# A change to a kernel

A Trainium2 kernel in raw Bass for eight cores. Each change is traced through the code before it is run; then its result is given, and at the end why.

## The inputs

From the reference program:

~~~python
kernel_name = 'mk_macaron_d1_jaxref_1024_c2f859'
def setup_inputs(seed: int = 0):
    np.random.seed(seed)
    _w = jnp.asarray
    def _L0_attn_setup():
        import jax, jax.numpy as jnp
        import numpy as np
        D_MODEL = 1024
        key = jax.random.key(seed)
        kx, kq, kk, kv = jax.random.split(key, 4)
        B, T, D = (4, 2048, D_MODEL)
        bound = np.sqrt(6.0 / D) / np.sqrt(3.0)
        x = jax.random.normal(kx, (B, T, D), dtype=jnp.float32)
        w_q = jax.random.uniform(kq, (D, D), jnp.float32, -bound, bound)
        w_k = jax.random.uniform(kk, (D, D), jnp.float32, -bound, bound)
        w_v = jax.random.uniform(kv, (D, D), jnp.float32, -bound, bound)
        return {'x': x, 'w_q': w_q, 'w_k': w_k, 'w_v': w_v}
    _L0_attn_in = _L0_attn_setup()
    def _L0_ffn_setup():
        import jax, jax.numpy as jnp
        import numpy as np
        EPS = 1e-05
        def _quantize(W):
            gamma = jnp.mean(jnp.abs(W))
            return jnp.clip(jnp.round(W / (gamma + EPS)), -1.0, 1.0)
        key = jax.random.key(seed)
        k_x, k_w1, k_b1, k_w2, k_b2 = jax.random.split(key, 5)
        n_embd = 1024
        d_ff = 4 * n_embd
        B, S = (4, 4096)
        bound1 = 1.0 / np.sqrt(n_embd)
        bound2 = 1.0 / np.sqrt(d_ff)
        x = jax.random.normal(k_x, (B, S, n_embd), dtype=jnp.float32)
        W1 = jax.random.uniform(k_w1, (d_ff, n_embd), jnp.float32, -bound1, bound1)
        b1 = jax.random.uniform(k_b1, (d_ff,), jnp.float32, -bound1, bound1)
        W2 = jax.random.uniform(k_w2, (n_embd, d_ff), jnp.float32, -bound2, bound2)
        b2 = jax.random.uniform(k_b2, (n_embd,), jnp.float32, -bound2, bound2)
        return {'x': x, 'W1': W1, 'b1': b1, 'W2': W2, 'b2': b2}
    _L0_ffn_in = _L0_ffn_setup()
    _d = {
        "L0_attn_x": _L0_attn_in["x"],
        "L0_attn_w_q": _L0_attn_in["w_q"],
        "L0_attn_w_k": _L0_attn_in["w_k"],
        "L0_attn_w_v": _L0_attn_in["w_v"],
        "L0_ffn_W1": _L0_ffn_in["W1"],
        "L0_ffn_b1": _L0_ffn_in["b1"],
        "L0_ffn_W2": _L0_ffn_in["W2"],
        "L0_ffn_b2": _L0_ffn_in["b2"],
    }
    _x0 = _d["L0_attn_x"]
    _d["L0_attn_x"] = jax.random.normal(jax.random.fold_in(jax.random.key(seed), 1), (16, 2048, 1024), dtype=_x0.dtype)
    del _x0
    return _d
~~~

## The kernel

This version passes the check below. Parts that the changes do not touch are left out, as marked.

~~~python
import numpy as np
import ml_dtypes
from contextlib import ExitStack
import concourse.bass as bass
import concourse.mybir as mybir
from concourse.bass_utils import run_bass_kernel_spmd
F32 = mybir.dt.float32
BF16 = mybir.dt.bfloat16
F16 = mybir.dt.float16
FP8 = mybir.dt.float8e4
ALU = mybir.AluOpType
ACTF = mybir.ActivationFunctionType
AX = mybir.AxisListType.X
D = 1024
DC = D // 128
T = 2048
NSEQ = 2
F = 4096
FC = F // 128
FS = F // 512
UT = 4
# ... lines 22 to 39 left out
    QUERIES + "S0 A2 V1 B1 S1 V2 A3 V3 B2 S2 V4 V5 B3 S3 V6 T0 V7 T1 R0 O0 T2 O1 T3 O2 X0 O3",
    QUERIES + "S0 A2 V1 B1 V2 S1 V3 A3 V4 B2 S2 V5 V6 B3 S3 T0 V7 T1 R0 O0 T2 O1 T3 O2 X0 O3",
# ... lines 42 to 49 stand in the diff
BANK = {"A11": ("A", (0, 2)), "S1": ("Y", (0, 1)), "A12": ("A", (1, 3)), "S2": ("A", (0, 2)),
        "S3": ("A", (0, 2)), "A22": ("A", (0, 2)), "S4": ("Y", (0, 1))}
# ... lines 52 to 54 left out
SEQ = [("P1", 0), ("P2", 0), ("P2", 1), ("P6", 0), ("P5", 0), ("P7", 0)]
for _q in range(1, FS):
    SEQ += [("P1", _q)] + ([("P2", _q + 1)] if _q + 1 < FS else [])
    SEQ += [("P4", _q - 1), ("P6", _q), ("P3", _q - 1), ("P5", _q), ("P7", _q)]
# ... lines 59 to 65 stand in the diff
LN_AT = {}
for _i in range(4):
    _k = BLOCKS.index(("C11", 2 * _i))
# ... lines 69 to 73 left out
class Ring:
# ... lines 75 to 77 left out
    def take(self):
        b = self.p
        self.p = (b + 1) % len(self.c)
        self.c[b] += 1
        return b, self.c[b]
# ... lines 83 to 85 left out
    def skip(self, m):
        for _ in range(m):
            self.take()
# ... lines 89 to 93 left out
def products(A, Y):
    at = {}
# ... lines 96 to 102 left out
def build_program():
# ... lines 104 to 109 left out
    wv = nc.dram_tensor("wv", [2, 128, DC, 512], F32, kind="ExternalInput").ap()
    b1r = nc.dram_tensor("b1r", [128, FC], F32, kind="ExternalInput").ap()
    b2r = nc.dram_tensor("b2r", [128, D], F32, kind="ExternalInput").ap()
    idm = nc.dram_tensor("id128", [128, 128], BF16, kind="ExternalInput").ap()
# ... lines 114 to 120 stand in the diff
    wv_d = nc.dram_tensor("wv_d", [2, 128, DC, 512], BF16, kind="Internal").ap()
    ctx = ExitStack()
# ... lines 123 to 125 left out
    big_bf = big.bitcast(BF16)
    big_h = big.bitcast(F16)
    big_f8 = big.bitcast(FP8)
# ... lines 129 to 140 left out
    V0, K0, AV0, XB0, X1 = 0, 4 * 4096, 8 * 4096, 10 * 4096, 11 * 2048
# ... lines 142 to 145 left out
    def AV_(h, ci, lo, hi):
        o = AV0 + h * 4096 + ci * 512
        return big_bf[:, o + lo:o + hi]
    rg = SB("rg", [128, 20480], FP8)
    rg_h = rg.bitcast(F16)
    tsum = rg_h[:, 0:3072].rearrange("p (k e) -> p k e", k=3)
# ... lines 152 to 157 stand in the diff
    def W2Q_(s):
        return rg[:, 0:8192] if s == 0 else big_f8[:, (12 + s) * 8192:(13 + s) * 8192]
    def W2_(fc, k):
        o = k * 4096 + fc % 8 * 512
# ... lines 162 to 165 left out
    def W2S_(r, fc):
        o = (13 + r) * 8192 + fc * 512
        return big_f8[:, o:o + 512]
    def WV_(c, h, ci):
        if c == 0:
            o = V0 + (1 + h) * 4096
# ... lines 172 to 177 stand in the diff
    def X_(c, i):
        if c % 2 == 0:
# ... lines 180 to 183 left out
    hb_t = hb[:, :].rearrange("p (f t) -> p f t", f=FC)
    def A_(i, j, pair):
        t = 2 * pair + i
        return hb_t[:, j * 16:(j + 1) * 16, t * 128:(t + 1) * 128]
# ... lines 188 to 193 stand in the diff
    def h_(fc, lo, hi):
        return hb[:, fc * 512 + lo:fc * 512 + hi]
# ... lines 196 to 204 left out
    xa = SB("xa", [128, 4096], F16)
    xa_bf = xa.bitcast(BF16)
    XT = (xa, big_h[:, XB0:XB0 + 4096])
# ... lines 208 to 212 left out
    xm = SB("xm", [128, D], BF16)
    xm_h = xm.bitcast(F16)
    ym = SB("ym", [128, D], BF16)
    ym_h = ym.bitcast(F16)
    b2h = SB("b2h", [128, D], F32)
    junk = b2h.bitcast(BF16)
    id_sb = SB("id_sb", [128, 128], BF16)
# ... lines 220 to 236 left out
        return ctx.enter_context(nc.psum_tensor(name, [128, 512], F32))
    pA = [PS(f"pA{i}") for i in range(4)]
# ... lines 239 to 244 stand in the diff
    freeA = [SEM(f"freeA{i}") for i in range(4)]
    fullY = [SEM(f"fullY{i}") for i in range(2)]
    freeY = [SEM(f"freeY{i}") for i in range(2)]
    fullT = [SEM(f"fullT{i}") for i in range(2)]
    freeT = [SEM(f"freeT{i}") for i in range(2)]
    dC = SEM("dC")
# ... lines 251 to 253 left out
    dF = [SEM(f"dF{i}") for i in range(21)]
    dW1 = [[SEM(f"dW1{i}_{g}") for g in range(4)] for i in range(2)]
# ... lines 256 to 263 stand in the diff
    v_h = SEM("v_h")
    dS1 = [SEM(f"dS1{i}") for i in range(3)]
    dGQ = SEM("dGQ")
    dGK = [SEM(f"dGK{i}") for i in range(2)]
    dT = [SEM(f"dT{i}") for i in range(2)]
    dGV = SEM("dGV")
    dB = SEM("dB")
    dTB = SEM("dTB")
    dW2 = [SEM(f"dW2{i}") for i in range(3)]
    g_t = SEM("g_t")
# ... lines 274 to 279 left out
    s_q = SEM("s_q")
# ... lines 281 to 284 left out
    v_xm = SEM("v_xm")
# ... lines 286 to 294 left out
    def ln_index():
        at, n = {}, 0
        at["LN1", 0] = n
        n += UT
        for kind, c in ORDER:
# ... lines 300 to 315 left out
    LN = ln_index()
    def steps(c):
        text = STEPS[place(c)] if c + 1 < NU else LAST
        return [(w[0], int(w[1])) for w in text.split()]
    def next_norm(c):
# ... lines 321 to 365 stand in the diff
            for j in range(16):
                if j == 6:
# ... lines 368 to 373 left out
            for j in range(16):
                e.wait_ge(s_q, j + 1)
                if j % 4:
                    load_w2(k, SLOT[k])
# ... lines 378 to 391 stand in the diff
                                in_=W2B_(j, k, piece)).then_inc(dB, 16)
# ... lines 393 to 399 stand in the diff
            if n >= len(ENTRIES):
                return
            what, k = ENTRIES[n]
            s = 13 + n % 3
            if what == "P":
                e.dma_start(out=big_f8[:, s * 8192:(s + 1) * 8192], in_=w2s[k]).then_inc(dW2[n % 3], 16)
            else:
# ... lines 407 to 425 stand in the diff
                return
            at = products(A, Y)
            norm = hooks(kind, c)
            for name, q in SEQ:
                n = pass_of(kind, c) * FS + q + 2
                if name in PIECE_END:
                    b, u = at[name, q]
# ... lines 433 to 438 stand in the diff
            which, cc = next_norm(c)
            for kind, n in steps(c):
                if kind == "Q":
                    A.take()
# ... lines 443 to 487 left out
        for kind, c in ORDER:
            if kind == "AT":
                attention(c)
            else:
# ... lines 492 to 508 stand in the diff
            return ps[:, 0:w].rearrange("p (b i) -> p b i", i=32)
        def gamma(mat):
            b, u = open_bank(Y, freeY)
# ... lines 512 to 518 left out
        def product_a():
            e.wait_ge(dGQ, 16)
            state["a"] = []
            for n in range(16):
# ... lines 523 to 528 stand in the diff
                                 start=(dc == 0), stop=(dc == DC - 1))
# ... lines 530 to 536 stand in the diff
                    e.wait_ge(s_q, fc // 2 + 1)
                w = W1S_(fc // 4 % 3, fc // 2 % 2)
                b, u = open_bank(A, freeA)
                for ci in range(DC):
# ... lines 541 to 543 left out
                m.then_inc(fullA[b], 1)
                if fc == FC - 3:
                    gamma(1)
        def product1(name, q, at, kind, c):
            b, u = at[name, q]
            n = pass_of(kind, c) * FS + q
            free, full, ps = (freeY, fullY, pY) if name in ("P5", "P3") else (freeA, fullA, pA)
            x, need = {"P1": (xt_(kind, 0, 0), 0), "P2": (xt_(kind, 0, 1), 0), "P6": (ts_(1), 2),
                       "P5": (ts_(0), 1), "P7": (xt_(kind, 1, 0), 3), "P3": (xt_(kind, 1, 1), 0),
                       "P4": (ts_(2), 4)}[name]
# ... lines 554 to 560 stand in the diff
                for ci in range(4):
                    o = W1_AT[name] * 1024 + ci * 256 + s * 128
                    m = e.matmul(ps[b][:, s * 256:(s + 1) * 256].rearrange("p (b i) -> p b i", i=32),
                                 W1P_(n % 2)[:, o:o + 128], x[:, :, ci, :],
# ... lines 565 to 567 left out
        def ffn1(kind, c):
# ... lines 569 to 571 left out
            at = products(A, Y)
            transposed("LN1" if kind == "FA" else "LN3", c)
            for name, q in SEQ:
                if name == "F":
                    for p in (FS // 2 - 2, FS // 2 - 1):
                        b, u = at["P4", p]
                        e.wait_ge(freeA[b], u)
                    e.wait_ge(v_h, 3 * FS * pass_of(kind, c) + H_HALF)
# ... lines 580 to 582 left out
        def h_ready(fc):
            if fc >= FC - 4:
                e.wait_ge(freeA[fc % 4], state["h"][fc % 4])
        def ffn2(kind, c):
            if kind == "FA" and c == 0:
                state["h"] = [A.used(b) for b in range(4)]
                banks = []
                for i in range(UT):
                    ring, free, full, ps = ((A, freeA, fullA, pA), (A, freeA, fullA, pA),
# ... lines 592 to 595 left out
                order = [(fc, i) for fc in range(FC // 2) for i in range(UT)]
                order += [(fc, i) for i in range(UT) for fc in range(FC // 2, FC)]
                for fc, i in order:
                    if fc % 2 == 0 and i == 0:
                        e.wait_ge(s_q, 16 + fc // 2 + 1)
                    if i == 0:
                        h_ready(fc)
                    for dh in range(2):
                        ps, full = banks[2 * i + dh]
                        m = e.matmul(ps[:], h_(fc, i * 128, (i + 1) * 128),
                                     W2_(fc, dh),
# ... lines 607 to 612 stand in the diff
                    if (q, pair) != (0, 0):
                        product2(kind, c, q, pair)
            state["ff2"] += 1
        def product2(kind, c, q, pair):
            name = PRODUCTS[q]
            m0 = state["ff2"]
            sums = {"S1": (1, 2), "S3": (3, 4), "S2": (5, 6), "S4": (7, 8)}
            ring, free, full, ps = {"A": (A, freeA, fullA, pA), "Y": (Y, freeY, fullY, pY)}[BANK[name][0]]
# ... lines 621 to 626 left out
            if name in sums:
                e.wait_ge(v_s, 8 * m0 + sums[name][pair])
# ... lines 629 to 638 left out
        def attention(c):
# ... lines 640 to 643 left out
            def queries(co):
                if co % 4 == 0 and c == 0:
                    for b, u in state["a"][co // 4 * DC + 4:(co // 4 + 1) * DC]:
                        e.wait_ge(freeA[b], u)
# ... lines 648 to 651 left out
                m.then_inc(fullA[b], 1)
                exp_at["Q", co] = (b, u)
            def scores(i):
                for ch in range(p + 1):
# ... lines 656 to 658 left out
                    for ci in range(DC):
                        if i == 0 and ch == 0:
                            qb, qu = exp_at["Q", ci]
                            e.wait_ge(freeA[qb], qu)
# ... lines 663 to 667 left out
                    m.then_inc(fullA[b], 1)
# ... lines 669 to 681 left out
            def p_transposes(i):
                nj = p * 4 + i + 1
                for j0 in range(0, nj, 8):
                    b, u = open_bank(R, freeT)
                    for j in range(j0, min(j0 + 8, nj)):
                        if j % 4 == 0:
                            eb, eu = exp_at[i, j // 4]
                            e.wait_ge(freeA[eb], eu)
                        m = e.transpose(pTb[b][:, (j - j0) * 128:(j - j0 + 1) * 128],
                                        P_(i, j * 128, (j + 1) * 128), id_sb[:])
                    m.then_inc(fullT[b], 1)
                    pt_at[i, j0 // 8] = (b, u)
            def outputs(i):
                nj = p * 4 + i + 1
                ring, free, full, ps = ((A, freeA, fullA, pA), (Y, freeY, fullY, pY))[i % 2]
# ... lines 697 to 701 left out
                for j in range(nj):
                    if j % 8 == 0:
                        tb, tu = pt_at[i, j // 8]
                        e.wait_ge(freeT[tb], tu)
                    for dh, b in ((0, b0), (1, b1)):
                        m = e.matmul(ps[b][:], PT_(i, j * 128, (j + 1) * 128),
# ... lines 708 to 714 stand in the diff
                elif kind == "S":
                    scores(n)
                elif kind == "V":
                    values(n)
                elif kind == "T":
                    p_transposes(n)
# ... lines 721 to 726 stand in the diff
                attention(c)
# ... lines 728 to 732 left out
    def vector_prog(e):
        A, Y, R = Ring(4), Ring(2), Ring(2)
        state = {"ff2": 0, "y_of": {}, "thr": 0, "cm": 0, "rows": 0, "b2": 0}
        def stats_first(which, c, i):
# ... lines 737 to 743 left out
            if n >= 4:
                e.wait_ge(v_xm, n - 3)
# ... lines 746 to 753 left out
        def stats(which, c, i):
            stats_first(which, c, i)
            stats_second(which, c, i)
        def norm(which, c, i):
            scaled(which, c, i)
# ... lines 759 to 783 stand in the diff
            e.tensor_tensor(ts_(1), xt_(kind, 1, 1), ts_(0), ALU.subtract).then_inc(v_t, 1)
            e.tensor_tensor(xt_(kind, 1, 0), xt_(kind, 1, 1), xt_(kind, 1, 0), ALU.subtract).then_inc(v_t, 1)
            e.wait_ge(v_t, n + 2)
            e.tensor_tensor(ts_(2), xt_(kind, 0, 1), ts_(1), ALU.subtract).then_inc(v_t, 1)
        def key_tiles(c):
            wait_turned(e, "LN2", c)
            keys = big_bf[:, K0:K0 + DC * T].rearrange("p (c t) -> p c t", c=DC)
            for i in range(UT):
                o = place(c) * 512 + i * 128
# ... lines 793 to 798 stand in the diff
            e.reduce_sum(gs[:, mat:mat + 1], pY[b][:, 0:16], axis=AX).then_inc(freeY[b], 1)
            e.wait_ge(freeY[b], u)
            e.tensor_scalar(gm[:, mat:mat + 1], gs[:, mat:mat + 1], 1.0 / (D * F), EPS_Q,
                            ALU.mult, ALU.add).then_inc(v_thr, 1)
# ... lines 803 to 805 left out
        def rounded(mat, j):
            e.tensor_scalar(w_slot(mat, j), w_slot(mat, j), inv[:, mat:mat + 1], MAGIC,
                            ALU.mult, ALU.add).then_inc(v_rnd, 1)
        def sum_abs(k):
            sem, count = w_sem(1, k)
            e.wait_ge(sem, count)
            e.reduce_sum(gp[:, 1, k:k + 1], w_slot(1, k), axis=AX, apply_absolute_value=True
                         ).then_inc(v_abs, 1)
        def ffn1(kind, c):
# ... lines 815 to 820 left out
            if kind == "FA" and c == 0:
                for j in range(3):
                    rounded(0, j)
                for fc in range(FC):
# ... lines 825 to 832 left out
                    e.wait_ge(fullA[b], u)
                    e.tensor_scalar(h_(fc, 0, 512), pA[b][:], b1_sb[:, fc:fc + 1], 0.0, ALU.add, ALU.max
                                    ).then_inc(freeA[b], 1)
# ... lines 836 to 841 left out
            at = products(A, Y)
            done = 3 * FS * pass_of(kind, c)
            def block(name, q, extra, f_half, t_half, ready):
                nonlocal done
                b, u = at[name, q]
                free, full, ps = (freeY, fullY, pY) if name in ("P5", "P3") else (freeA, fullA, pA)
                e.wait_ge(full[b], u)
                xb, xu = at[ready, q]
                e.wait_ge(freeA[xb], xu)
# ... lines 851 to 868 left out
        def ffn2(kind, c):
            if kind == "FA" and c == 0:
                for j in range(2, 16):
                    rounded(1, j)
                for i in range(UT):
                    ring, free, full, ps = ((A, freeA, fullA, pA), (A, freeA, fullA, pA),
# ... lines 875 to 877 left out
                    for dh in range(2):
                        b, u = ring.take()
                        e.wait_ge(full[b], u)
                        xt = X_(c, i)[:, dh * 512:(dh + 1) * 512]
# ... lines 882 to 889 stand in the diff
            last = {}
            def add(name, pair):
                i, k = BLOCK[name]
                ring, free, full, ps = {"A": (A, freeA, fullA, pA), "Y": (Y, freeY, fullY, pY)}[BANK[name][0]]
# ... lines 894 to 898 left out
                e.wait_ge(full[b], u)
# ... lines 900 to 907 stand in the diff
                e.tensor_tensor(s3[:, pair], A_(1, 0, pair), A_(1, 1, pair), ALU.add).then_inc(v_s, 1)
            for pair in range(2):
                e.wait_ge(v_s, m0 + pair + 1)
                e.tensor_tensor(A_(1, 0, pair), A_(0, 0, pair), A_(1, 0, pair), ALU.subtract).then_inc(v_s, 1)
            for pair in range(2):
                e.wait_ge(g_b2, b2_index(kind, c, 2 * pair + 1))
                add("A11", pair)
                e.wait_ge(v_s, m0 + 4)
                e.tensor_tensor(A_(0, 0, pair), s3[:, pair], A_(0, 0, pair), ALU.subtract).then_inc(v_s, 1)
# ... lines 917 to 922 left out
            for pair in range(2):
                add("A12", pair)
                e.wait_ge(v_s, m0 + 5 + pair)
                e.tensor_tensor(A_(0, 1, pair), A_(0, 1, pair), A_(0, 0, pair), ALU.subtract).then_inc(v_s, 1)
# ... lines 927 to 937 left out
        def attention(c):
# ... lines 939 to 941 left out
            def queries(co):
                b, u = A.take()
                e.wait_ge(fullA[b], u)
                e.tensor_copy(Q_(co, 0, 512), pA[b][:]).then_inc(freeA[b], 1)
            def maxima(i):
# ... lines 947 to 950 left out
                for ch in range(p + 1):
                    b, u = A.take()
                    banks[i, ch] = (b, u)
                    e.wait_ge(fullA[b], u)
# ... lines 955 to 959 left out
            def probabilities(i):
# ... lines 961 to 964 left out
                for j0 in range(0, nj, 8):
                    b, u = R.take()
                    w = min(8, nj - j0) * 128
                    e.wait_ge(fullT[b], u)
                    e.tensor_copy(PT_(i, j0 * 128, j0 * 128 + w), pTb[b][:, 0:w]).then_inc(freeT[b], 1)
            def outputs(i):
                r = c * UT + i
                b, u = banks[i, p]
                e.wait_ge(freeA[b], u)
# ... lines 974 to 979 left out
                ring, free, full, ps = ((A, freeA, fullA, pA), (Y, freeY, fullY, pY))[i % 2]
# ... lines 981 to 991 left out
            for kind, n in steps(c):
# ... lines 993 to 1002 left out
                elif kind == "A":
                    stats(which, cc, n)
                elif kind == "B":
# ... lines 1006 to 1018 stand in the diff
                attention(c)
# ... lines 1020 to 1028 stand in the diff
            if k == "AT" and cc + 1 < NU:
                seq.append(("FA", cc + 1))
            if k == "FA" and cc > 0:
                seq.append(("FB", cc - 1))
        seq.append(("FB", NU - 1))
        return seq.index((kind, c)) * UT + i + 1
    def scalar_prog(e):
        A, Y = Ring(4), Ring(2)
        state = {"abs": 0, "rows": 0}
# ... lines 1038 to 1047 left out
        def sum_abs(mat, j):
            sem, count = w_sem(mat, j)
            e.wait_ge(sem, count)
            if state["abs"] > 0:
                e.wait_ge(s_abs, state["abs"])
            e.activation(junk[:, :], w_slot(mat, j), ACTF.Abs, accum_out=gp[:, mat, j:j + 1]).then_inc(s_abs, 1)
            state["abs"] += 1
        def quantize(mat, j):
            e.wait_ge(v_rnd, 16 * mat + j + 1)
            if mat == 0:
                src = w_slot(mat, j)
                fs = j // 2
# ... lines 1060 to 1067 stand in the diff
                if j >= 4:
                    e.wait_ge(s_q, 16 + j - 3)
            e.activation(dst, src, ACTF.Sign, bias=mag_ap, saturate=False).then_inc(s_q, 1)
        def ffn1(kind, c):
# ... lines 1072 to 1085 left out
            at = products(A, Y)
            def kept(name, q, dst, f_half, func):
                b, u = at[name, q]
                e.wait_ge(fullA[b], u)
                for s in range(2):
                    fc = 4 * q + 2 * f_half + s
# ... lines 1092 to 1098 stand in the diff
                        b, u = at["P2", q - 1]
                        e.wait_ge(freeA[b], u)
# ... lines 1101 to 1115 left out
        def ffn2(kind, c):
            if kind == "FA" and c == 0:
                for j in range(16):
                    quantize(1, j)
# ... lines 1120 to 1127 stand in the diff
            A.more(A_USES)
            Y.more(Y_USES)
        def attention(c):
            p = place(c)
            which, cc = next_norm(c)
            def exponentials(i):
# ... lines 1134 to 1136 left out
                for ch in range(p + 1):
                    b, u = A.take()
                    w = 512 if ch < p else (i + 1) * 128
                    e.activation(P_(i, ch * 512, ch * 512 + w), pA[b][:, 0:w], ACTF.Exp,
                                 bias=negb[:, i:i + 1], accum_out=rs[:, i, ch:ch + 1]
                                 ).then_inc(freeA[b], 1)
# ... lines 1143 to 1146 left out
            for kind, n in steps(c):
# ... lines 1148 to 1153 left out
                elif kind == "O":
                    (A, Y)[n % 2].skip(2)
# ... lines 1156 to 1171 stand in the diff
                            in_=wv_d[h].rearrange("p c d -> p (c d)")).then_inc(dAV[h], 16)
        for dst, src in ((id_sb, idm), (mask_sb, mask), (ones_sb, onesf), (b1_sb, b1r)):
            e.dma_start(out=dst[:], in_=src).then_inc(dC, 16)
# ... lines 1175 to 1180 left out
        for kind, c in ORDER:
# ... lines 1182 to 1188 left out
    def gpsimd_prog(e):
        def add_b2(which, c):
            for i in range(UT):
                e.wait_ge(v_xm, LN[which, c] + i + 1)
# ... lines 1193 to 1240 stand in the diff
                add_b2("LN1", c + 1)
            elif kind == "AT":
                add_b2("LN3", c)
# ... lines 1244 to 1290 left out
~~~

## The check

Each version is built for the chip and then run in the instruction-level simulator with its race detector on. The run must end, and the outputs must be finite and agree with the reference within bounds. A version can fail by a data race, a semaphore race, a deadlock, NaN or inf, wrong values, a read of memory that it has not written, or a refusal by the build. The simulator fills memory that was never written with NaN and refuses most reads of bytes that still belong to an earlier tile. The race detector takes semaphore waits and drains, with what follows from them, as order. Queue order serves between TensorE's matmuls and transposes, except in the row-tile case below; on another engine it does not order a compute instruction's write after an earlier compute instruction's read, whatever the distance. It also counts as data races, when nothing orders them, two engines on one PSUM bank and 32-partition quadrant, reads included; two matmuls from different row tiles of one tiling mode into one bank and quadrant; and two Pool instructions in which different Q7 cores both read or both write the same 16 partitions, the cores being counted from each operand's start partition. A wait on an engine's compute instruction covers its earlier compute instructions. Most reads of SBUF or PSUM bytes last written under another tensor's name are refused, padding included.

## Change 1, to the kernel above

~~~diff
--- before.py
+++ after.py
@@ -42,8 +42,9 @@
 )
 LAST = ("Q0 Q1 Q2 Q3 Q4 Q5 Q6 Q7 V0 S0 V1 V2 S1 V3 V4 S2 V5 V6 S3 T0 V7 T1 "
         "O0 A0 T2 B0 O1 A1 T3 B1 O2 A2 B2 O3 A3 B3 R0 X0")
-SLOT = [13, 14, 15, 12] + list(range(12))
-W1_SLOT = {j: j // 4 * 3 + j % 4 - 1 for j in range(16) if j % 4}
+FREED = [11] + list(range(11))
+SLOT = [13, 14, 15, 12] + FREED
+W1_SLOT = {j: FREED[j // 4 * 3 + j % 4 - 1] for j in range(16) if j % 4}
 MAGIC = 1.5 * 2 ** 23
 DVE_SUMS = (3, 7, 11, 15)
 PRODUCTS = ("A11", "S1", "A12", "S2", "S3", "A22", "S4")
@@ -59,7 +60,6 @@
 SEQ += [("F", 0), ("P4", FS - 1), ("P3", FS - 1)]
 PIECES = (("P1",), ("P2",), ("P6", "P5", "P7"), ("P3", "P4"))
 PIECE_END = {"P1": 0, "P2": 1, "P7": 2, "P3": 3}
-PIECE_AT = (0, 1, 2, 5, 7)
 W1_AT = {"P1": 0, "P2": 1, "P6": 2, "P5": 3, "P7": 4, "P3": 5, "P4": 6}
 BLOCKS = [({"P1": "C11", "P7": "C22", "P3": "C12"}[n], q) for n, q in SEQ if n in ("P1", "P7", "P3")]
 H_HALF = 1 + max(k for k, (n, q) in enumerate(BLOCKS) if q < FS // 2)
@@ -114,7 +114,8 @@
     onesf = nc.dram_tensor("onesf", [128, 128], F32, kind="ExternalInput").ap()
     mask = nc.dram_tensor("mask", [128, 128], BF16, kind="ExternalInput").ap()
     out = nc.dram_tensor("out", [NSEQ * T, D], F32, kind="ExternalOutput").ap()
-    w1q = nc.dram_tensor("w1q", [FS, 128, 7 * 1024], FP8, kind="Internal").ap()
+    w1b = nc.dram_tensor("w1b", [FS, 128, 4096], FP8, kind="Internal").ap()
+    w1q = nc.dram_tensor("w1q", [FS, 128, 4096], FP8, kind="Internal").ap()
     lnx = nc.dram_tensor("lnx", [3 * NU, 16, 32, 4, 256], F16, kind="Internal").ap()
     lnk = nc.dram_tensor("lnk", [3 * NU, 16, 32, 4, 256], BF16, kind="Internal").ap()
     w2s = nc.dram_tensor("w2s", [7, 128, 16 * 512], FP8, kind="Internal").ap()
@@ -152,6 +153,8 @@
     def W1S_(s, fh):
         o = 8192 + s * 4096 + fh * 2048
         return rg[:, o:o + 2048]
+    def W1_(s):
+        return rg[:, 8192 + s * 4096:8192 + (s + 1) * 4096]
     def W1P_(parity):
         o = 6144 + (1 - parity) * 7168
         return rg[:, o:o + 7168]
@@ -172,6 +175,7 @@
         else:
             o = (13 + (ENTRY["AT", c] + h) % 3) * 4096
         return big_bf[:, o + ci * 512:o + (ci + 1) * 512]
+    tb2 = big_f8[:, 3 * 8192:4 * 8192].rearrange("p (a d) -> p a d", a=2)
     def W2B_(j, k, piece):
         return W2Q_(2 * j + piece)[:, k * 4096:(k + 1) * 4096]
     x03 = SB("x03", [128, 4 * D], F32)
@@ -188,6 +192,7 @@
     s3 = SB("s3", [128, 2, 16, 128], BF16)
     tb = s3.bitcast(FP8).reshape([128, 2, 4096])
     part = s3.bitcast(F32).reshape([128, 4, 2, 256])
+    id_h = part.bitcast(F16).reshape([128, 4096])[:, 0:128]
     P1_PART, P7_PART = part[:, 0], part[:, 1]
     def P6_PART(q):
         return part[:, 2 + q % 2]
@@ -239,6 +244,8 @@
     pY = [PS(f"pY{i}") for i in range(2)]
     pT = [PS(f"pT{i}") for i in range(2)]
     pTb = [t.bitcast(BF16) for t in pT]
+    pTh = [t.bitcast(F16) for t in pT]
+    pAb = [t.bitcast(BF16) for t in pA]
     def SEM(name):
         return ctx.enter_context(nc.semaphore(name))
     fullA = [SEM(f"fullA{i}") for i in range(4)]
@@ -256,8 +263,8 @@
     dTS = [SEM(f"dTS{i}") for i in range(2)]
     g_w1 = SEM("g_w1")
     dWr = SEM("dWr")
-    dWr0 = SEM("dWr_pool")
-    dT0 = SEM("dT_pool")
+    v_id = SEM("v_id")
+    dRL = [SEM(f"dRL{i}") for i in range(3)]
     v_tr = SEM("v_tr")
     v_t = SEM("v_t")
     v_k = SEM("v_k")
@@ -321,45 +328,34 @@
         return ("LN1", c + 1) if c + 1 < NU else ("LN3", c)
     def pass_of(kind, c):
         return [k for k in ORDER if k[0] != "AT"].index((kind, c)) - 1
-    def wait_written(e, n):
-        if n > UT:
-            e.wait_ge(dWr, 16 * (n - UT))
-        else:
-            e.wait_ge(dWr0, 16 * n)
+    def tile_of(which, c, i):
+        return LN[which, c] - 2 * UT + i
     def wait_turned(e, which, c):
         u = LN[which, c] // 4
-        if u > 0:
-            e.wait_ge(dT[u % 2], 64 * ((u + 1) // 2))
-        else:
-            e.wait_ge(dT0, 64)
-    def ln_write_on(e, which, c, i):
-        n = LN[which, c] + i
-        src, dst = (ym, lnk) if which == "LN2" else (ym_h, lnx)
-        e.wait_ge(v_tr, n + 1)
-        e.dma_start(out=dst[n // 4, (n % 4) * 4:(n % 4 + 1) * 4].rearrange("a j q e -> (a j) (q e)"),
-                    in_=src[:, :]).then_inc(dWr if n >= UT else dWr0, 16)
-    def ln_read_on(e, which, c):
-        n = LN[which, c]
-        if which == "LN2":
-            src = lnk[n // 4]
-            dst = xa_bf
-        else:
-            src = lnx[n // 4]
-            dst = XT[which == "LN3"]
-        wait_written(e, n + UT)
-        for q in range(4):
-            e.dma_start(out=dst[32 * q:32 * q + 32, 0:4096].rearrange("j (a e) -> j a e", a=16),
-                        in_=src[:, :, q, :].rearrange("a j e -> j a e")
-                        ).then_inc(dT[n // 4 % 2] if n >= UT else dT0, 16)
+        e.wait_ge(dT[u % 2], 64 * (u // 2))
     def sync_prog(e):
         A, Y = Ring(4), Ring(2)
         def load_x(c, i):
             e.dma_start(out=X_(c, i), in_=x[(c * UT + i) * 128:(c * UT + i + 1) * 128, :]
                         ).then_inc(dX[x_sem(c, i)], 16)
         def ln_write(which, c, i):
-            ln_write_on(e, which, c, i)
+            n = tile_of(which, c, i)
+            src, dst = (ym, lnk) if which == "LN2" else (ym_h, lnx)
+            e.wait_ge(v_tr, n + 1)
+            e.dma_start(out=dst[n // 4, (n % 4) * 4:(n % 4 + 1) * 4].rearrange("a j q e -> (a j) (q e)"),
+                        in_=src[:, :]).then_inc(dWr, 16)
         def ln_read(which, c):
-            ln_read_on(e, which, c)
+            n = tile_of(which, c, 0)
+            if which == "LN2":
+                src = lnk[n // 4]
+                dst = xa_bf
+            else:
+                src = lnx[n // 4]
+                dst = XT[which == "LN3"]
+            e.wait_ge(dWr, 16 * (n + UT))
+            for q in range(4):
+                e.dma_start(out=dst[32 * q:32 * q + 32, 0:4096].rearrange("j (a e) -> j a e", a=16),
+                            in_=src[:, :, q, :].rearrange("a j e -> j a e")).then_inc(dT[n // 4 % 2], 16)
         def load_w2(k, s):
             e.dma_start(out=slot(s), in_=w2t[k]).then_inc(dF[s], 16)
         def start():
@@ -378,14 +374,13 @@
                     k += 1
                 if j % 2 == 1:
                     fs = j // 2
-                    e.dma_start(out=w1q[fs, :, 0:2048], in_=W1S_(fs % 3, 0)).then_inc(dS1[fs % 3], 16)
-                    e.dma_start(out=w1q[fs, :, 6144:7168], in_=W1S_(fs % 3, 1)[:, 1024:2048]
-                                ).then_inc(dS1[fs % 3], 16)
+                    e.dma_start(out=w1b[fs], in_=W1_(fs % 3)).then_inc(dS1[fs % 3], 16)
             e.wait_ge(s_abs, 32 - len(DVE_SUMS))
             e.dma_start(out=b2h[:], in_=b2r).then_inc(dB2, 16)
-            e.wait_ge(s_q, 32)
+            e.wait_ge(s_q, 16 + 5)
             for i in range(UT):
                 load_x(1, i)
+            e.wait_ge(s_q, 32)
             for j, k, at in ((0, 0, "A11"), (1, 0, "A12"), (1, 1, "S4")):
                 for piece in range(2):
                     e.dma_start(out=w2s[PRODUCTS.index(at), :, piece * 4096:(piece + 1) * 4096],
@@ -393,7 +388,7 @@
             for i in range(2):
                 e.wait_ge(dTS[i], 16 * FS // 2)
             for i in range(3):
-                e.wait_ge(dS1[i], 32 * len([f for f in range(FS) if f % 3 == i]))
+                e.wait_ge(dS1[i], 16 * len([f for f in range(FS) if f % 3 == i]))
             for g in range(4):
                 load_w1(0, g)
         def load_entry(n):
@@ -407,19 +402,28 @@
                 e.dma_start(out=big_bf[:, s * 4096:(s + 1) * 4096], in_=wv_d[k].rearrange("p c d -> p (c d)")
                             ).then_inc(dW2[n % 3], 16)
         def load_w1(n, g):
-            lo, hi = PIECE_AT[g] * 1024, PIECE_AT[g + 1] * 1024
-            e.dma_start(out=W1P_(n % 2)[:, lo:hi], in_=w1q[n % FS, :, lo:hi]).then_inc(dW1[n % 2][g], 16)
+            fs, to, sem = n % FS, W1P_(n % 2), dW1[n % 2][g]
+            if g < 2:
+                e.dma_start(out=to[:, g * 1024:(g + 1) * 1024], in_=w1b[fs, :, g * 1024:(g + 1) * 1024]
+                            ).then_inc(sem, 16)
+            elif g == 2:
+                e.dma_start(out=to[:, 2048:5120], in_=w1q[fs, :, 0:3072]).then_inc(sem, 16)
+            else:
+                e.dma_start(out=to[:, 5120:6144], in_=w1q[fs, :, 3072:4096]).then_inc(sem, 16)
+                e.dma_start(out=to[:, 6144:7168], in_=w1b[fs, :, 3072:4096]).then_inc(sem, 16)
+        def first_entries():
+            e.wait_ge(dTB, 64)
+            for n in range(3):
+                load_entry(n)
         def hooks(kind, c):
             if kind == "FA":
                 return ("LN3", c - 1) if c > 0 else None
             return ("LN2", c + 1) if c + 1 < NU else None
         def first_loads():
             e.wait_ge(dB, 96)
-            e.wait_ge(dTB, 64)
+            e.wait_ge(g_t, 4)
             for g in range(4):
                 load_w1(1, g)
-            for n in range(3):
-                load_entry(n)
         def ffn1(kind, c):
             if kind == "FA" and c == 0:
                 A.skip(FC)
@@ -433,6 +437,8 @@
                     e.wait_ge(fullY[b] if name == "P3" else fullA[b], u)
                     if n < PASSES * FS:
                         load_w1(n, PIECE_END[name])
+                if n == 4 and name == "P7":
+                    first_entries()
                 if norm and name == "P7" and q % 2 == 1:
                     ln_write(*norm, q // 2)
         def attention(c):
@@ -492,17 +498,34 @@
                 ffn1(kind, c)
                 ffn2(kind, c)
                 if kind == "FA" and c == 0:
-                    A.skip(16)
+                    A.skip(20)
         for i in range(8):
             e.wait_ge(dO[i], 16 * (NU // 2))
     def tensor_prog(e):
         A, Y, R = Ring(4), Ring(2), Ring(2)
-        state = {"ff2": 0}
+        state = {"ff2": 0, "keys": [], "rows": []}
         def open_bank(ring, free):
             b, u = ring.take()
             if u > 1:
                 e.wait_ge(free[b], u - 1)
             return b, u
+        def flipped(which, i, ps, idm):
+            n = LN[which, 0] + i
+            src = [(xm, ym), (xm_h, ym_h)][which == "LN1"][n % 2]
+            e.wait_ge(v_xm, n + 1)
+            for ci in range(DC):
+                m = e.transpose(ps[:, ci * 128:(ci + 1) * 128], src[:, ci * 128:(ci + 1) * 128], idm)
+            return m
+        def first_rows():
+            e.wait_ge(v_id, 1)
+            for i in range(UT):
+                b, u = open_bank(R, freeT)
+                state["rows"].append((b, u))
+                flipped("LN1", i, pTh[b], id_h).then_inc(fullT[b], 1)
+        def first_keys(i):
+            b, u = open_bank(A, freeA)
+            state["keys"].append((b, u))
+            flipped("LN2", i, pAb[b], id_sb[:]).then_inc(fullA[b], 1)
         def transposed(which, c):
             wait_turned(e, which, c)
         def wide(ps, w):
@@ -523,6 +546,8 @@
                 kb, hf = n % DC, n // DC
                 if kb == 0:
                     e.wait_ge(dGK[hf], 16)
+                if n == 5:
+                    first_keys(UT - 1)
                 b, u = open_bank(A, freeA)
                 for dc in range(DC):
                     m = e.matmul(pA[b][:], WQT[:, dc, kb * 128:(kb + 1) * 128], WKT[hf][:, dc, :],
@@ -530,7 +555,8 @@
                 m.then_inc(fullA[b], 1)
                 state["a"].append((b, u))
         def ffn1_direct():
-            transposed("LN1", 0)
+            for b, u in state["rows"]:
+                e.wait_ge(freeT[b], u)
             x8 = xa.rearrange("p (b c i) -> p b c i", c=DC, i=32)
             for fc in range(FC):
                 if fc % 2 == 0:
@@ -554,7 +580,7 @@
             if q == 0 and need:
                 e.wait_ge(v_t, 4 * pass_of(kind, c) + need)
             g = [k for k in range(4) if name in PIECES[k]][0]
-            e.wait_ge(dW1[n % 2][g], 16 * (n // 2 + 1))
+            e.wait_ge(dW1[n % 2][g], (32 if g == 3 else 16) * (n // 2 + 1))
             if u > 1:
                 e.wait_ge(free[b], u - 1)
             for s in range(2):
@@ -607,6 +633,8 @@
                                      start=(fc == 0), stop=(fc == FC - 1))
                         if fc == FC - 1:
                             m.then_inc(full, 1)
+                    if fc == FC - 1 and i > 0:
+                        first_keys(i - 1)
                 return
             for q in range(7):
                 for pair in range(2):
@@ -708,7 +736,11 @@
                                      V_(j, dh * 512, (dh + 1) * 512), start=(j == 0), stop=(j == nj - 1))
                         if j == nj - 1:
                             m.then_inc(full[b], 1)
-            e.wait_ge(v_k, UT * (c + 1))
+            if c == 0:
+                for b, u in state["keys"]:
+                    e.wait_ge(freeA[b], u)
+            else:
+                e.wait_ge(v_k, UT * c)
             for kind, n in steps(c):
                 if kind == "Q":
                     queries(n)
@@ -721,6 +753,7 @@
                 elif kind == "O":
                     outputs(n)
         e.wait_ge(dC, 64)
+        first_rows()
         gamma(0)
         for kind, c in ORDER:
             if kind == "AT":
@@ -759,25 +792,28 @@
             turn(which, c, i)
         def scaled(which, c, i):
             n = LN[which, c] + i
-            flat = xm if which == "LN2" else xm_h
+            if n < 2 * UT:
+                flat = [(xm, ym), (xm_h, ym_h)][which == "LN1"][n % 2]
+            else:
+                flat = xm if which == "LN2" else xm_h
             e.wait_ge(s_rs, n + 1)
-            if n > 0:
-                e.wait_ge(v_tr, n)
+            if n > 2 * UT:
+                e.wait_ge(v_tr, n - 2 * UT)
             e.tensor_scalar(flat[:, :], X_(c, i), mv[:, n % 4, 0:1], rstd[:, n % 4:n % 4 + 1],
                             ALU.subtract, ALU.mult).then_inc(v_xm, 1)
         def turn(which, c, i):
             n = LN[which, c] + i
             flat, turned = (xm, ym) if which == "LN2" else (xm_h, ym_h)
             e.wait_ge(v_xm, n + 1)
-            if n > 0:
-                wait_written(e, n)
+            if n > 2 * UT:
+                e.wait_ge(dWr, 16 * (n - 2 * UT))
             e.transpose(turned[:, :].rearrange("p (q b i) -> p q b i", q=4, b=DC),
                         flat[:, :].rearrange("p (b q j) -> p q b j", b=DC, q=4)).then_inc(v_tr, 1)
         def operand_sums(kind, c):
             n = 4 * pass_of(kind, c)
             wait_turned(e, "LN1" if kind == "FA" else "LN3", c)
             if n == 0:
-                e.wait_ge(dTB, 64)
+                e.wait_ge(g_t, 4)
                 e.wait_ge(dB, 96)
             e.tensor_tensor(ts_(0), xt_(kind, 1, 0), xt_(kind, 0, 0), ALU.subtract).then_inc(v_t, 1)
             e.wait_ge(v_t, n + 1)
@@ -793,6 +829,30 @@
                 e.tensor_copy(keys[:, :, o:o + 128].rearrange("p c (b i) -> p b c i", i=32),
                               xa_bf[:, i * 1024:(i + 1) * 1024].rearrange("p (b c i) -> p b c i", c=DC, i=32)
                               ).then_inc(v_k, 1)
+        def first_keys(i):
+            b, u = A.take()
+            keys = big_bf[:, K0:K0 + DC * T].rearrange("p (c t) -> p c t", c=DC)
+            e.wait_ge(fullA[b], u)
+            e.tensor_copy(keys[:, :, i * 128:(i + 1) * 128], pAb[b][:, :].rearrange("p (c t) -> p c t", c=DC)
+                          ).then_inc(freeA[b], 1)
+        def first_rows():
+            e.wait_ge(dC, 64)
+            e.tensor_copy(id_h, id_sb[:]).then_inc(v_id, 1)
+            def rows(i):
+                b, u = R.take()
+                e.wait_ge(fullT[b], u)
+                e.tensor_copy(xa[:, i * 1024:(i + 1) * 1024].rearrange("p (b c i) -> p c b i", c=DC, i=32),
+                              pTh[b][:, :].rearrange("p (c b i) -> p c b i", c=DC, i=32)).then_inc(freeT[b], 1)
+            for i in range(2):
+                stats("LN1", 0, i)
+            for i in range(2):
+                scaled("LN1", 0, i)
+            for i in range(2):
+                rows(i)
+                stats("LN1", 0, i + 2)
+                scaled("LN1", 0, i + 2)
+            for i in range(2, UT):
+                rows(i)
         def scale(mat):
             b, u = Y.take()
             e.wait_ge(fullY[b], u)
@@ -882,8 +942,13 @@
                         e.scalar_tensor_tensor(xt, ps[b][:], 0.5, xt, ALU.mult, ALU.add).then_inc(free[b], 1)
                         marks.append((free, b, u))
                     state["y_of"][c, i] = marks
+                    if i > 0:
+                        first_keys(i - 1)
                     stats("LN2", 0, i)
-                    norm("LN2", 0, i)
+                    scaled("LN2", 0, i)
+                A.skip(5)
+                first_keys(UT - 1)
+                A.skip(11)
                 return
             m0 = 8 * state["ff2"]
             state["ff2"] += 1
@@ -900,8 +965,6 @@
                 xt = X_(c, 2 * pair + i)[:, k * 512:(k + 1) * 512]
                 e.scalar_tensor_tensor(xt, ps[b][:], 0.5, xt, ALU.mult, ALU.add).then_inc(free[b], 1)
                 last[pair, i, k] = (free, b, u)
-            if m0 == 0:
-                e.wait_ge(dTB, 64)
             for b in range(4):
                 e.wait_ge(freeA[b], A.used(b))
             for pair in range(2):
@@ -1006,13 +1069,7 @@
                     norm(which, cc, n)
                 elif kind == "X":
                     operand_sums("FA" if c + 1 < NU else "FB", cc)
-        def layer_norm(which, c):
-            stats(which, c, 0)
-            for i in range(UT):
-                if i + 1 < UT:
-                    stats(which, c, i + 1)
-                norm(which, c, i)
-        layer_norm("LN1", 0)
+        first_rows()
         scale(0)
         for kind, c in ORDER:
             if kind == "AT":
@@ -1020,9 +1077,6 @@
             else:
                 ffn1(kind, c)
                 ffn2(kind, c)
-                if kind == "FA" and c == 0:
-                    A.skip(16)
-                    key_tiles(0)
     def b2_index(kind, c, i):
         seq = [("FA", 0)]
         for k, cc in ORDER:
@@ -1060,8 +1114,7 @@
                 dst = W1S_(fs % 3, j % 2)
                 if fs >= 3:
                     e.wait_ge(fullA[3], fs - 2)
-                    e.wait_ge(dS1[fs % 3], 32 * (fs // 3))
-                    e.wait_ge(g_w1, 4 * (fs - 2))
+                    e.wait_ge(dS1[fs % 3], 16 * (fs // 3))
             else:
                 src = w_slot(mat, j).rearrange("p (f k d) -> p f k d", f=2, k=2)
                 dst = W2Q_(j // 4).rearrange("p (k f d) -> p f k d", k=2, f=8)[:, j % 4 * 2:j % 4 * 2 + 2]
@@ -1092,7 +1145,8 @@
                     m = e.activation(dst[:, s], pA[b][:, s * 256:(s + 1) * 256], func, bias=b1_sb[:, fc:fc + 1])
                 m.then_inc(freeA[b], 1)
             if pass_of(kind, c) == 0:
-                e.wait_ge(dTB, 64)
+                for i in range(2):
+                    e.wait_ge(dTS[i], 16 * FS // 2)
             for name, q in SEQ:
                 if name == "P1":
                     if q > 0:
@@ -1120,8 +1174,6 @@
                 Y.skip(1)
                 for i in range(UT):
                     inv_std("LN2", 0, i)
-                    if i + 1 < UT:
-                        ln_write_on(e, "LN2", 0, i)
                 A.skip(4)
                 Y.skip(2)
                 return
@@ -1156,16 +1208,15 @@
                 elif kind == "A":
                     inv_std(which, cc, n)
         def product_a():
+            A.skip(UT - 1)
             for n in range(16):
                 kb, hf = n % DC, n // DC
+                if n == 5:
+                    A.skip(1)
                 b, u = A.take()
                 e.wait_ge(fullA[b], u)
                 e.activation(AV_(hf, kb, 0, 512), pA[b][:], ACTF.Copy, scale=1.0 / 32.0
                              ).then_inc(freeA[b], 1)
-                if n == 2:
-                    ln_write_on(e, "LN2", 0, UT - 1)
-                if n == 4:
-                    ln_read_on(e, "LN2", 0)
             e.wait_ge(dGV, 32)
             for h in range(2):
                 e.dma_start(out=big_bf[:, V0 + (1 + h) * 4096:V0 + (2 + h) * 4096],
@@ -1193,48 +1244,57 @@
                 e.tensor_tensor(X_(c, i), X_(c, i), b2h[:], ALU.add).then_inc(g_b2, 1)
         e.memset(mag_t[:], -MAGIC)
         e.memset(eps_t[:], EPS_LN).then_inc(g_h, 1)
-        for i in range(UT):
-            ln_write_on(e, "LN1", 0, i)
-        ln_read_on(e, "LN1", 0)
-        for fs in range(FS):
-            e.wait_ge(s_q, 2 * fs + 2)
-            if fs >= 2:
-                e.wait_ge(dTS[fs % 2], 16 * (fs // 2))
-            f0, f1 = W1S_(fs % 3, 0), W1S_(fs % 3, 1)
-            s2, s1, s3_, s4 = [tb[:, fs % 2, k * 1024:(k + 1) * 1024] for k in range(4)]
-            e.tensor_tensor(s3_, f0[:, 0:1024], f1[:, 0:1024], ALU.subtract, saturate=False).then_inc(g_w1, 1)
-            e.tensor_tensor(s1, f1[:, 0:1024], f1[:, 1024:2048], ALU.add, saturate=False).then_inc(g_w1, 1)
-            e.wait_ge(g_w1, 4 * fs + 2)
-            e.tensor_tensor(s2, s1, f0[:, 0:1024], ALU.subtract, saturate=False).then_inc(g_w1, 1)
-            e.wait_ge(g_w1, 4 * fs + 3)
-            e.tensor_tensor(s4, f0[:, 1024:2048], s2, ALU.subtract, saturate=False).then_inc(g_w1, 1)
-            e.wait_ge(g_w1, 4 * fs + 4)
-            e.dma_start(out=w1q[fs, :, 2048:6144], in_=tb[:, fs % 2]).then_inc(dTS[fs % 2], 16)
         e.wait_ge(dB2, 16)
         e.tensor_scalar(b2h[:], b2h[:], 0.5, None, ALU.mult).then_inc(g_h, 1)
         e.wait_ge(g_h, 2)
         add_b2("LN1", 0)
-        e.wait_ge(s_q, 16 + 8)
+        e.wait_ge(s_q, 16 + 9)
         e.dma_start(out=WQT, in_=wqT).then_inc(dGQ, 16)
         for hf in range(2):
             e.dma_start(out=WKT[hf], in_=wkT[hf]).then_inc(dGK[hf], 16)
         for dh in range(2):
             e.dma_start(out=wv_d[dh], in_=wv[dh]).then_inc(dGV, 16)
+        order = [5, 6, 7, 0, 1, 2, 3, 4]
+        slots = [fs % 3 for fs in order[:3]]
+        def reload(k):
+            fs, s = order[k], slots[k % 3]
+            e.wait_ge(dS1[fs % 3], 16 * (fs // 3 + 1))
+            e.dma_start(out=W1_(s), in_=w1b[fs]).then_inc(dRL[s], 16)
+        loads = [0, 0, 0]
+        e.wait_ge(fullA[3], FC // 4)
+        for k, fs in enumerate(order):
+            w = slots[k % 3]
+            if k >= 3:
+                loads[w] += 1
+                e.wait_ge(dRL[w], 16 * loads[w])
+            if k >= 2:
+                e.wait_ge(dTS[k % 2], 16 * (k // 2))
+            f0, f1 = W1_(w)[:, 0:2048], W1_(w)[:, 2048:4096]
+            s2, s1, s3_, s4 = [tb[:, k % 2, m * 1024:(m + 1) * 1024] for m in range(4)]
+            e.tensor_tensor(s3_, f0[:, 0:1024], f1[:, 0:1024], ALU.subtract, saturate=False).then_inc(g_w1, 1)
+            e.tensor_tensor(s1, f1[:, 0:1024], f1[:, 1024:2048], ALU.add, saturate=False).then_inc(g_w1, 1)
+            e.wait_ge(g_w1, 4 * k + 2)
+            e.tensor_tensor(s2, s1, f0[:, 0:1024], ALU.subtract, saturate=False).then_inc(g_w1, 1)
+            e.wait_ge(g_w1, 4 * k + 3)
+            e.tensor_tensor(s4, f0[:, 1024:2048], s2, ALU.subtract, saturate=False).then_inc(g_w1, 1)
+            e.wait_ge(g_w1, 4 * k + 4)
+            e.dma_start(out=w1q[fs], in_=tb[:, k % 2]).then_inc(dTS[k % 2], 16)
+            if k + 3 < FS:
+                reload(k + 3)
         e.wait_ge(s_q, 32)
+        e.wait_ge(fullA[3], 14)
         n = 0
-        for i in range(2):
-            e.wait_ge(dTS[i], 16 * FS // 2)
         for at, plus, minus in (("S3", (1, 1), (0, 1)), ("S1", (0, 1), (0, 0)), ("S2", (1, 1), None),
                                 ("A22", (1, 0), None)):
             if n > 0:
                 e.wait_ge(dTB, 16 * n)
             for piece in range(2):
-                x1 = W2B_(*minus, piece) if minus else tb[:, piece]
-                e.tensor_tensor(tb[:, piece], W2B_(*plus, piece), x1, ALU.subtract, saturate=False
+                x1 = W2B_(*minus, piece) if minus else tb2[:, piece]
+                e.tensor_tensor(tb2[:, piece], W2B_(*plus, piece), x1, ALU.subtract, saturate=False
                                 ).then_inc(g_t, 1)
             n += 1
             e.wait_ge(g_t, 2 * n)
-            e.dma_start(out=w2s[PRODUCTS.index(at)], in_=tb[:, :, :].rearrange("p a d -> p (a d)")
+            e.dma_start(out=w2s[PRODUCTS.index(at)], in_=tb2.rearrange("p a d -> p (a d)")
                         ).then_inc(dTB, 16)
         for kind, c in ORDER:
             if kind == "AT" and c + 1 < NU:
~~~

### Trace

1. The diff, hunk by hunk:
 - `SLOT` and `W1_SLOT` go through `FREED`. `PIECE_AT` goes.
 - DRAM `w1b` appears and `w1q` shrinks to 4096 columns.
 - New views `W1_`, `tb2` (bytes of `big` slot 3), `id_h` (first bytes of `s3`), `pTh`, `pAb`.
 - New semaphores `v_id`, `dRL`; `dWr0` and `dT0` go.
 - `tile_of` counts from `LN - 8`; `wait_turned` is renumbered.
 - Sync: one store per `fs` into `w1b`, x(1) loaded at `s_q` 21, new `load_w1`, `first_entries`.
 - TensorE: `first_rows`, `first_keys`, new waits.
 - VectorE: `scaled`, `turn`, `first_rows`, `first_keys`, changed skips.
 - ScalarE: waits and skips.
 - Pool: W1 sums moved after the loads of wq/wk/wv, with `reload`; W2 sums in `tb2`.

2. Slots. `FREED` is [11,0,...,10]. W1 j=1 sits in 11, j=2 in 0, j=15 in 10. `load_w2(k, SLOT[k])` reuses those in the same order. `s_q` 21 means k=0..4 are quantized: slots 13, 14, 15, 12, 11. `X1` = 11*2048 fp32 words covers slots 11 and 12, so the early x(1) load is clear. `s_q` 25 adds k=5..8, slots 0..3, the four slots' worth that WQT and the WKT halves need. The exact offsets of WQT and WKT are left out.

3. First rows. `id_h` is written by VectorE after `dC` 64; PE waits `v_id` 1. Source, identity and `pTh` are all F16, and eight 128-column outputs fill 2 KiB, one bank. R takes b0 u1, b1 u1, b0 u2, b1 u2; the third waits `freeT[0]` 1. `scaled` 2 rewrites `xm`, but `rows(0)` has waited `fullT` for its transpose; `ym` at 3 follows `rows(1)`. Each token tile lands as (b c i), feature 32q+j on the partition, as the old path placed it. `ffn1_direct` waits `freeT` for every entry of `state["rows"]`. `id_h` shares bytes with `tb`; Pool writes `tb` only after `fullA[3]` 8, later than the PE reads. Closed.

4. First keys: do the four A rings agree? After 32 direct takes and 4 in `ffn2` each bank is at 9. PE: keys 0..2 take b0, b1, b2 at u10; a0 is b3 u10; a1..a4 are b0..b3 at u11; key 3 is b0 u12; a5..a7 are b1..b3 u12; a15 is b3 u14. VectorE takes 4+3, skips 5, takes 1, skips 11. ScalarE skips 3, then 1 at n=5. Sync skips 20. All agree.
 Deadlock? VectorE at i=1 waits for key 0, which needs `v_xm` 5, incremented at i=0. Key 3 needs a1 released by ScalarE, which needs nothing later from VectorE. No cycle. Writing K (slots 4..7) follows second-half matmuls that waited `s_q` 32. Closed.

5. LN counters. LN2 of chunk 0 is indices 4..7, as the old `n >= UT` split fits; the table itself is left out. Tile 8 becomes 0, `dT[0]` is awaited at 64 for u=2, `dT[1]` at 64 for u=3, and 128 at u=4. `turn` and `scaled` wait from n=9. At n=8, `xm` and `ym` were last read by transposes whose `fullA` VectorE already awaited. `v_k` becomes `UT*c`, matching `key_tiles` from c=1. Closed on the printed lines.

6. W1 layout. `w1b` columns are f0 (P1, P2) and f1. Group 2 takes s2, s1, s3 (3072 columns); group 3 takes s4 and f1's second half with 32 per load, and the wait uses 32. `P4` precedes `P3` in `SEQ`, so reloading at P3 is late enough. Closed.

7. `tb2` in slot 3: can WKT still be read there? Pool waits `fullA[3]` 14, which is a15. `S2` and `A22` subtract the previous `tb2`, the same chain as before. `g_t` 4 covers S3 and S1, the only readers of `W2Q_(0)`, so `tsum` and `load_w1(1)` may overwrite it. `first_entries` waits `dTB` 64 before slots 13..15. The dropped `dTB` waits on `s3` are replaced by `dTS` 64 on ScalarE. Closed.

8. Reload. `order` starts 5, 6, 7 in slots 2, 0, 1, the last contents of the W1 buffers. At k=0 Pool does its four sums, waits `g_w1` 4, then `reload(3)`: fs=0, s=2, `e.wait_ge(dS1[0], 16)`, DMA into `W1_(2)`. Pool's own reads are ordered, and PE's by `fullA[3]` 8.
 Who else reads `W1_(2)`? Sync's `e.dma_start(out=w1b[fs], in_=W1_(fs % 3)).then_inc(dS1[fs % 3], 16)` for fs=5. It completes at `dS1[2]` = 32.

9. Is that 32 awaited before the write? Quantize of fs=5 waits `dS1[2]` 16, the store of fs=2; there is no fs=8. Sync awaits 32 in `start`, but Pool takes nothing from sync after that before its reload. Pool's waits are `dB2` 16, `g_h` 2, `v_xm` 1 to 4, `s_q` 25, `fullA[3]` 8, `g_w1`, and `dS1[0]` 16, already implied by quantize of fs=3.
 The same at k=1: slot 0, store fs=6 needing `dS1[0]` 48, while the wait is `dS1[1]` 16. At k=2: slot 1, store fs=7 needing `dS1[1]` 48, while the wait is `dS1[2]` 16. The wait protects reading `w1b`, never the store still leaving the slot.

10. Could `dB2` order it? The b2h load is issued on sync after all eight stores. The Trainium skill's DMA page says that on one queue of one SDMA engine a later completion means earlier descriptors have finished reading; it also says completion is not FIFO per issuing engine and that the dependable order is the completion semaphore. Both transfers have 128 partitions and spread over 16 engines, so on the chip the reads are likely over. The check's order is semaphore waits and what follows from them; a wait on b2h's semaphore is not a wait on `dS1[2]`. Whether the detector credits queue order between DMAs is not stated, so some doubt remains.

11. Weighing. Rings, layouts, slot frees and counters agree, and no cycle is seen. The one open access is `reload(3)` overwriting `W1_(2)` with no wait on the store of fs=5 from it, repeated for slots 0 and 1. The forecast is a data race in SBUF between sync's store and Pool's load; a pass is possible only if waiting for the b2h load counts for the earlier stores.

Verdict before the run: it fails with a data race (chance of passing: 42 in 100).

### Result

The version passed the check. It also gave the right result on a Trainium2 chip.

## Why change 1 passed

A near version failed with a data race:

~~~text
RaceCondition: Single-core race (core 0)
WRITE(rg) without proper synchronization with prior op WRITE(rg) that updates dRL0 to 16, but this WRITE only waited on dRL0 >= 0. Both are SDMA packets (numbered per (queue, engine) ring, over the whole run, in the order their producers registered them): prior is packets on SWDGE queue 0 (qPoolDynamic) engines 0,1,2,3,4,5,6,7,8,9,10,11,12,13,14,15 (#8 on engine 0); current is packets on SWDGE queue 0 (qPoolDynamic) engines 0,1,2,3,4,5,6,7,8,9,10,11,12,13,14,15 (#12 on engine 0): same ring (engine 0), but no packet from #8 up to (not including) #12 carries DMB or WB, and a bit on the later pac [cut]
[cut]
~~~

From that version to this one:

~~~diff
--- before.py
+++ after.py
@@ -1256,13 +1256,13 @@
             e.dma_start(out=wv_d[dh], in_=wv[dh]).then_inc(dGV, 16)
         order = [5, 6, 7, 0, 1, 2, 3, 4]
+        slots = [fs % 3 for fs in order[:3]]
         def reload(k):
-            fs, s = order[k], order[k - 3] % 3
+            fs, s = order[k], slots[k % 3]
             e.wait_ge(dS1[fs % 3], 16 * (fs // 3 + 1))
             e.dma_start(out=W1_(s), in_=w1b[fs]).then_inc(dRL[s], 16)
         loads = [0, 0, 0]
-        at = [5 % 3, 6 % 3, 7 % 3]
         e.wait_ge(fullA[3], FC // 4)
         for k, fs in enumerate(order):
-            w = at[k % 3]
+            w = slots[k % 3]
             if k >= 3:
                 loads[w] += 1
~~~

The easiest place to break is the slot rotation in `reload`. `slots = [fs % 3 for fs in order[:3]]` is [2, 0, 1], and both `slots[k % 3]` in `reload` and `w = slots[k % 3]` use it. `reload(6)` runs in trip k=3, after `e.wait_ge(dRL[w], 16 * loads[w])` has seen `dRL[2]` at 16, and it rewrites slot 2. `reload(7)` follows the same wait on `dRL[0]` and rewrites slot 0.

The near version took `order[k - 3] % 3`. This agrees for k=3, 4, 5 (2, 0, 1), but at k=6 `order[3]` is 0, so it gives slot 0, which `reload(4)` had just been sent to fill. Pool had waited on `dRL[2]` only. That is the pair in the message, since only `reload(4)` and then `reload(6)` write slot 0 and count on `dRL[0]`: a `rg` write that takes `dRL0` to 16 and a later write that "only waited on dRL0 >= 0". The message itself states that the same ring does not order the two writes.

The older stores out of these slots are reads. All eight are issued on sync before the load of `b2h`, and Pool passes `e.wait_ge(dB2, 16)` first. The Trainium skill's DMA page says that on one queue of one engine a later completion means earlier descriptors have finished reading. Both transfers span 128 partitions, so all 16 engines. That this wait is what satisfied the detector is likely; the run prints no reason.

The trace in hindsight. Step 10 went wrong. It cited the rule that closes the case, then set it aside with "a wait on b2h's semaphore is not a wait on `dS1[2]`". The stores only read `rg`, so the page's guarantee about reads is sufficient. The caution about completion that is not FIFO concerns later DMAs on fewer engines, and step 10 itself found 16 for both. Step 9's "Pool takes nothing from sync after that before its reload" is true, because sync's own wait on `dS1` comes late in `start`. What step 9 left out is that `e.wait_ge(dB2, 16)`, which it lists, comes from a sync load issued after the stores of fs=5, 6 and 7. Step 11's "The one open access" rests on that omission and is false with step 10. Step 7's "the only readers of `W2Q_(0)`" holds for Pool's sums alone: sync's `A11` store reads it too, and the waits on `dB` 96 cover that.

Step 8 worked `reload(3)` and step 9 went on to the next two slots; no step reached `reload(6)` or `reload(7)`, where a slot is filled a second time. Working out `slots[k % 3]` for k=6 and k=7 against the `dRL` wait of trips 3 and 4 would have closed that risk from the printed code. The fault that the trace forecast is not in the version.

To carry over. When a buffer is refilled by DMA, separate write after read from write after write. By the DMA page, a later data descriptor's completion on the same queue of the same engine covers earlier reads but not earlier writes, so follow the slot formula to the second refill of each slot and find the semaphore wait that covers the first.
